# A change to a kernel

A Trainium2 kernel in raw Bass. Each change is traced through the code before it is run; then its result is given, and at the end why.

## The inputs

From the reference program:

~~~python
kernel_name = 'mk_metaformer_d1_conv_nhwc384_1a5eb8'
_drawn_inputs = setup_inputs
def setup_inputs(seed: int = 0):
    np.random.seed(seed)
    _w = jnp.asarray
    def _rec_inputs():
        import jax
        import jax.numpy as jnp
        _gk = jax.random.key(seed)
        x = -0.0005963 + 1.001 * jax.random.normal(jax.random.fold_in(_gk, 1), (8, 32, 32, 384), jnp.float32)
        return x
    x = _rec_inputs()
    def _L0_conv_setup():
        import jax, jax.numpy as jnp
        import numpy as np
        B, H, W, DIM = (8, 32, 32, 384)
        HEAD_DIM = 32
        NUM_HEADS = DIM // HEAD_DIM
        ATTN_DIM = NUM_HEADS * HEAD_DIM
        GP_NUM = 20
        key = jax.random.key(seed)
        k1, k2, k3, k4 = jax.random.split(key, 4)
        x = jax.random.normal(k1, (B, H, W, DIM), dtype=jnp.float32)
        W_qkv = jax.random.normal(k2, (DIM, 3 * ATTN_DIM), dtype=jnp.float32) * DIM ** (-0.5)
        gp_w = jax.random.normal(k3, (GP_NUM, DIM), dtype=jnp.float32) * DIM ** (-0.5)
        t_param = jnp.ones((1,), dtype=jnp.float32)
        W_proj = jax.random.normal(k4, (ATTN_DIM, DIM), dtype=jnp.float32) * ATTN_DIM ** (-0.5)
        return {'x': x, 'W_qkv': W_qkv, 'gp_w': gp_w, 't_param': t_param, 'W_proj': W_proj}
    _L0_conv_all = _L0_conv_setup()
    _L0_conv_in = {k: v for k, v in _L0_conv_all.items() if k in ('W_qkv', 'gp_w', 't_param', 'W_proj', )}
    del _L0_conv_all
    def _L0_ffn_setup():
        import jax, jax.numpy as jnp
        import numpy as np
        D_MODEL = 384
        D_FF = 1536
        key = jax.random.key(seed)
        k_x, k1, k2, k3, k4 = jax.random.split(key, 5)
        std = 0.02
        return {'x': jax.random.normal(k_x, (16, 2048, D_MODEL), dtype=jnp.float32), 'c_fc_1': std * jax.random.normal(k1, (1536, 32), dtype=jnp.float32), 'c_fc_2': std * jax.random.normal(k2, (1, 12), dtype=jnp.float32), 'c_proj_1': std * jax.random.normal(k3, (32, 1536), dtype=jnp.float32), 'c_proj_2': std * jax.random.normal(k4, (12, 1), dtype=jnp.float32)}
    _L0_ffn_all = _L0_ffn_setup()
    _L0_ffn_in = {k: v for k, v in _L0_ffn_all.items() if k in ('c_fc_1', 'c_fc_2', 'c_proj_1', 'c_proj_2', )}
    del _L0_ffn_all
    return {
        "x": x,
        "L0_conv_W_qkv": _L0_conv_in["W_qkv"],
        "L0_conv_gp_w": _L0_conv_in["gp_w"],
        "L0_conv_t_param": _L0_conv_in["t_param"],
        "L0_conv_W_proj": _L0_conv_in["W_proj"],
        "L0_ffn_c_fc_1": _L0_ffn_in["c_fc_1"],
        "L0_ffn_c_fc_2": _L0_ffn_in["c_fc_2"],
        "L0_ffn_c_proj_1": _L0_ffn_in["c_proj_1"],
        "L0_ffn_c_proj_2": _L0_ffn_in["c_proj_2"],
    }
def setup_inputs(seed=0):
    import zlib
    import numpy as np
    out = dict(_drawn_inputs(seed))
    spreads = {}
    factors = {'L0_conv_gp_w': 8.0,
     'L0_ffn_c_fc_1': 8.0,
     'L0_ffn_c_fc_2': 8.0,
     'L0_ffn_c_proj_1': 8.0,
     'L0_ffn_c_proj_2': 8.0}
    for name, (base, spread) in spreads.items():
        noise = np.random.default_rng([zlib.crc32(name.encode()), seed]).standard_normal(out[name].shape)
        drawn = base * np.exp(spread * noise) if base else spread * noise
        out[name] = jnp.asarray(drawn.astype(out[name].dtype))
    for name, factor in factors.items():
        out[name] = (out[name] * factor).astype(out[name].dtype)
    return out
~~~

## The kernel

This version passes the check below. Parts that the changes do not touch are left out, as marked.

~~~python
from contextlib import ExitStack
import concourse.bass as bass
from concourse import mybir
F32 = mybir.dt.float32
F32R = mybir.dt.float32r
ALU = mybir.AluOpType
ACT = mybir.ActivationFunctionType
X = mybir.AxisListType.X
P = 128
BATCH, TOK, DIM = 8, 1024, 384
HEAD_DIM, GP_NUM, FF = 32, 20, 1536
HEADS = DIM // HEAD_DIM
HG = P // HEAD_DIM
GROUPS = HEADS // HG
KC = DIM // P
TT = TOK // P
CH = 512
NC = TOK // CH
KRON = 32
KIN = DIM // KRON
FB = FF // P
NT = HG * TT
SCALE = float(HEAD_DIM) ** -0.5
SPLIT = 3 * HEAD_DIM
AUG = SPLIT + 2
def metaformer_layer(nc, x, w_qkv, w_proj, gp_blocks, t_param, fc1, fc2, p1, p2, out):
    x_t = x.rearrange("b (t p) c -> b t p c", p=P)
    out_t = out.rearrange("b (t p) c -> b t p c", p=P)
    with ExitStack() as ctx:
        def sb(name, shape, dt=F32):
            return ctx.enter_context(nc.sbuf_tensor(name, shape, dt))
        def sem(name):
            return ctx.enter_context(nc.semaphore(name))
        wqkv = sb("wqkv", [P, KC, 3 * DIM])
        wproj = sb("wproj", [P, KC, DIM])
        gpb = sb("gpb", [P, GROUPS, HG * GP_NUM])
        fc1_s = sb("fc1_s", [P, FF], F32R)
        fc2_row = sb("fc2_row", [P, DIM])
        p1_s = sb("p1_s", [P, FB, KRON])
        p2_s = sb("p2_s", [P, DIM])
        ident = sb("ident", [P, P])
        tpar = sb("tpar", [P, 8])
        x_in = sb("x_in", [P, 4, DIM])
        xn_t = sb("xn_t", [P, KC, TOK])
        attn_t = sb("attn_t", [P, GROUPS, TOK])
        y = sb("y", [P, 4, DIM])
        z = sb("z", [P, 4, KRON])
        z_s = sb("z_s", [P, CH], F32R)
        x_stats_s = sb("x_stats_s", [P, TT, 8])
        x_var = sb("x_var", [P, TT])
        x_rstd = sb("x_rstd", [P, TT])
        y_stats_s = sb("y_stats_s", [P, 4, 8])
        y_var = sb("y_var", [P, 4])
        y_rstd = sb("y_rstd", [P, 4])
        minus_half = sb("minus_half", [P, 4])
        eps1 = sb("eps1", [P, 1])
        eps2 = sb("eps2", [P, 4])
        src = sb("src", [P, TOK])
        hi = [sb(f"{n}_hi", [P, TOK], F32R) for n in ("q", "k", "g")]
        lo = [sb(f"{n}_lo", [P, TOK], F32R) for n in ("q", "k", "g")]
        gw = sb("gw", [P, NT, HEAD_DIM])
        gmax = sb("gmax", [P, NT])
        gsum = sb("gsum", [P, NT])
        grec = sb("grec", [P, NT])
        v_s = sb("v_s", [P, TOK])
        q_st = sb("q_st", [AUG, HG, TOK], F32R)
        k_st = sb("k_st", [AUG, HG, TOK], F32R)
        ga_st = sb("ga_st", [SPLIT, HG, TOK], F32R)
        gb_st = sb("gb_st", [SPLIT, HG, TOK], F32R)
        neg_max = sb("neg_max", [P, NT])
        row_sum = sb("row_sum", [P, NT])
        log_sum = sb("log_sum", [P, NT])
        neg_lse = sb("neg_lse", [P, NT])
        lse_hi = sb("lse_hi", [TT, P], F32R)
        lse_lo = sb("lse_lo", [TT, P], F32R)
        attn = sb("attn", [P, 2 * HG, TOK])
        csum = sb("csum", [P, 2, HG])
        crec = sb("crec", [P, 2, HG])
        vc = sb("vc", [P, 2, HG, HEAD_DIM])
        fc1_raw = attn[:, 4:6, :].rearrange("p a n -> p (a n)")[:, 0:FF]
        x_late = attn[:, 0:4, 0:DIM]
        k_src = attn[:, 2 * HG - 1, :]
        yn = attn[:, 0:4, CH:CH + DIM]
        mlp_part = attn[:, 6, CH:2 * CH]
        ps = ctx.enter_context(nc.psum_tensor("ps", [P, 8, CH], F32))
        def wide(slot):
            return ps[:, 2 * slot:2 * slot + 2, :].rearrange("p a n -> p (a n)")
        weights_in, t_in, ident_ok, const_ok = sem("weights_in"), sem("t_in"), sem("ident_ok"), sem("const_ok")
        t_neg, t_exp, t_act, t_dve, fc1_ok = sem("t_neg"), sem("t_exp"), sem("t_act"), sem("t_dve"), sem("fc1_ok")
        x_loaded = [sem("x_loaded0"), sem("x_loaded1")]
        x_stat, x_var_ok, x_rstd_ok, xn_ok = sem("x_stat"), sem("x_var_ok"), sem("x_rstd_ok"), sem("xn_ok")
        side_mm = [sem("side_mm0"), sem("side_mm1")]
        side_free = [sem("side_free0"), sem("side_free1")]
        split_hi, q_split, k_split, g_split = sem("split_hi"), sem("q_split"), sem("k_split"), sem("g_split")
        stacked = [sem(f"stacked{h}") for h in range(HG)]
# ... lines 96 to 98 left out
        lse_in = [sem(f"lse_in{h}") for h in range(HG)]
        st_mm, st_exp, gg_mm, a_ok, c_ok, vc_ok = sem("st_mm"), sem("st_exp"), sem("gg_mm"), sem("a_ok"), sem("c_ok"), sem("vc_ok")
        av_mm, av_ev = sem("av_mm"), sem("av_ev")
        y_in = [sem("y_loaded0"), sem("y_loaded1")]
        pj_mm, y_ok, y_stat, y_var_ok, y_rstd_ok, z_ok = sem("pj_mm"), sem("y_ok"), sem("y_stat"), sem("y_var_ok"), sem("y_rstd_ok"), sem("z_ok")
        z_tp, zh_ok, zl_ok = sem("z_tp"), sem("zh_ok"), sem("zl_ok")
        h_mm, h_ok, p_mm, p_ev, e_mm, out_ok = sem("h_mm"), sem("h_ok"), sem("p_mm"), sem("p_ev"), sem("e_mm"), sem("out_ok")
        stored = [sem("stored0"), sem("stored1")]
        dve_step, pool_step = sem("dve_step"), sem("pool_step")
        passed = {"sp": sem("sp_passed"), "pool": sem("pool_passed"), "dve": sem("dve_passed")}
        def stand_alone(engine, name):
            engine.sem_inc(passed[name], 1)
        def side_work(g, more):
            if g < GROUPS - 1:
                return [(0, "g", 0, 1), (1, "g", 1, 1), (2, "v", 0, 4), (6, "v", 1, 4), (10, "q", 0, 3),
                        (13, "q", 1, 3), (14, "lse", 0, 1), (17, "logit", 0, 1), (18, "logit", 1, 1),
                        (19, "k", 0, 3), (22, "lse", 1, 1), (23, "k", 1, 3), (30, "lse", 2, 1), (NT, "lse", 3, 1)]
            if more:
                return ([(0, "g", 0, 1), (1, "g", 1, 1), (2, "v", 0, 2), (4, "v", 1, 2), (5, "x", 0, 1)] +
                        [(6 + t, "x", t, 1) for t in range(1, TT)] +
                        [(14, "lse", 0, 1), (15, "q", 0, 2), (17, "q", 1, 2), (20, "logit", 0, 1),
                         (21, "logit", 1, 1), (22, "lse", 1, 1), (23, "k", 0, 3), (26, "k", 1, 3),
                         (30, "lse", 2, 1), (NT, "lse", 3, 1)])
            return [(0, "g", 0, 1), (1, "g", 1, 1), (2, "v", 0, 4), (6, "v", 1, 4), (14, "lse", 0, 1),
                    (22, "lse", 1, 1), (30, "lse", 2, 1), (NT, "lse", 3, 1)]
        FIRST = [(0, "x", t, 1) for t in range(TT)] + [(0, w, i, 1) for w in ("q", "logit", "k") for i in range(2)]
        PER_BATCH = [len(side_work(g, True)) for g in range(GROUPS)]
        BEFORE = [sum(PER_BATCH[:g]) for g in range(GROUPS)]
        def side_count(b, g, n):
            if b is None:
                return n // 2
            return len(FIRST) // 2 + b * (sum(PER_BATCH) // 2) + (BEFORE[g] + n) // 2
        def side_bank(b, g, n):
            return n % 2 if b is None else (BEFORE[g] + n) % 2
        def wait_side(engine, signal, b, g, more, what, part):
            work = FIRST if b is None else side_work(g, more)
            n = [w[1:3] for w in work].index((what, part))
            engine.wait_ge(signal[side_bank(b, g, n)], side_count(b, g, n) + 1)
        def run(engine, side, scores, products, post):
            for n, (_, what, part, _) in enumerate(FIRST):
                side(None, 0, True, n, what, part, 0)
            def batch(b, more):
                for g in range(GROUPS):
                    scores(b, g, more)
                    products(b, g, more)
                post(b, more)
            with engine.Fori(0, BATCH - 1) as b:
                batch(b, True)
            batch(BATCH - 1, False)
        def between(lag, i, side, b, g, more, u):
            for n, (at, what, part, length) in enumerate(side_work(g, more)):
                due = min(max(at + length - 1 + lag(what), 0), NT - 1) if at < NT else NT
                if due == i:
                    side(b, g, more, n, what, part, u + 1)
        block = ctx.enter_context(nc.Block())
        @block.sync
        def _(sp):
# ... lines 156 to 161 left out
            def halves(dram, b, c):
                return dram[b, 4 * c:4 * c + 4].rearrange("t p c -> p t c")
            def load_x(b, c):
                sp.dma_start((x_in, x_late)[c][:, :, :], halves(x_t, b, c)).then_inc(x_loaded[c], 16)
            def load_y(b, c):
                sp.wait_ge(stored[c], 16 * b + 1)
                stand_alone(sp, "sp")
                sp.dma_start((y, x_in)[c][:, :, :], halves(x_t, b, c)).then_inc(y_in[c], 16)
            def stack(parts, dst, h, signal):
                rows = slice(HEAD_DIM * h, HEAD_DIM * (h + 1))
                for r, part in enumerate(parts):
                    sp.dma_start(dst[HEAD_DIM * r:HEAD_DIM * (r + 1), h, :].bitcast(F32),
                                 part[rows, :].bitcast(F32)).then_inc(signal, 16)
            def stack_qk(h):
                stack((hi[0], hi[0], lo[0]), q_st, h, stacked[h])
                stack((hi[1], lo[1], hi[1]), k_st, h, stacked[h])
            def stack_g(h):
                stack((hi[2], hi[2], lo[2]), ga_st, h, g_stacked)
                stack((hi[2], lo[2], hi[2]), gb_st, h, g_stacked)
            def restack_qk(u, h):
                if h == 0:
                    sp.wait_ge(k_split, u + 1)
                    stand_alone(sp, "sp")
                sp.wait_ge(st_mm, u * NT * NC - NC * (HG - 1 - h) + 1)
                stand_alone(sp, "sp")
                stack_qk(h)
            def g_stacks_free(u):
                sp.wait_ge(g_split, u + 1)
                stand_alone(sp, "sp")
                sp.wait_ge(gg_mm, u * NT + 1)
                stand_alone(sp, "sp")
            def load_lse(b, g, more, h):
                wait_side(sp, side_free, b, g, more, "lse", h)
                stand_alone(sp, "sp")
                for r, part in enumerate((lse_hi, lse_lo)):
                    sp.dma_start(q_st[SPLIT + r:SPLIT + r + 1, h, :].bitcast(F32).rearrange("o (t n) -> o t n", n=P),
                                 part[:, :].bitcast(F32)).then_inc(lse_in[h], 16)
            for c in range(NC):
                load_x(0, c)
            sp.wait_ge(k_split, 1)
            for h in range(HG):
                stack_qk(h)
            def scores(b, g, more):
                u = b * GROUPS + g
                if g > 0:
                    restack_qk(u, 0)
                    if g == GROUPS - 1 and more:
                        sp.wait_ge(av_mm, (u * TT - 1) * NC)
                        stand_alone(sp, "sp")
                        load_x(b + 1, 1)
                    for h in range(1, HG):
                        restack_qk(u, h)
                g_stacks_free(u)
                stack_g(0)
                load_lse(b, g, more, 0)
                stack_g(1)
                stack_g(2)
                load_lse(b, g, more, 1)
                stack_g(3)
                load_lse(b, g, more, 2)
                if g == GROUPS - 2 and more:
                    sp.wait_ge(stored[1], 16 * b + 1)
                    stand_alone(sp, "sp")
                    load_x(b + 1, 0)
                if g == GROUPS - 1:
                    load_y(b, 0)
                    if more:
                        wait_side(sp, side_mm, b, g, more, "x", 3)
                        stand_alone(sp, "sp")
                    load_y(b, 1)
                load_lse(b, g, more, 3)
            def post(b, more):
                if more:
                    for h in range(HG):
                        restack_qk(b * GROUPS + GROUPS, h)
                for c in range(NC):
                    sp.wait_ge(out_ok, b * TT + 4 * c + 5)
                    stand_alone(sp, "sp")
                    sp.dma_start(halves(out_t, b, c), (y, x_in)[c][:, :, :]).then_inc(stored[c], 16)
            run(sp, lambda *a: None, scores, lambda *a: None, post)
            for c in range(NC):
                sp.wait_ge(stored[c], 16 * BATCH + 1)
        @block.gpsimd
        def _(pool):
            pool.memset(ident[:, :], 0.0).then_inc(pool_step, 1)
            pool.sem_inc(vc_ok, 1)
            pool.memset(minus_half[:, :], -0.5).then_inc(pool_step, 1)
            pool.memset(eps1[:, :], 1e-6).then_inc(pool_step, 1)
# ... lines 250 to 254 left out
            pool.wait_ge(weights_in, 16 * 7)
            pool.tensor_copy(fc1_s[:, :], fc1_raw[:, :]).then_inc(fc1_ok, 1)
            pool.wait_ge(fc1_ok, 1)
            pool.tensor_tensor(fc1_s[64:P, :], fc1_raw[64:P, :], fc1_s[64:P, :].bitcast(F32),
                               ALU.subtract).then_inc(fc1_ok, 1)
            pool.wait_ge(fc1_ok, 2)
            def x_inverse_std(b, t):
                n = b * TT + t + 1
                pool.wait_ge(x_stat, n)
                pool.tensor_tensor(x_var[:, t:t + 1], x_stats_s[:, t, 7:8], eps1[:, :], ALU.add).then_inc(x_var_ok, 1)
                pool.wait_ge(x_var_ok, n)
                pool.tensor_tensor(x_rstd[:, t:t + 1], x_var[:, t:t + 1], minus_half[:, 0:1],
                                   ALU.pow).then_inc(x_rstd_ok, 1)
            def split(i, whole, u, n, done):
                stand_alone(pool, "pool")
                pool.tensor_copy(hi[i][:, :], whole[:, :]).then_inc(split_hi, 1)
                pool.wait_ge(split_hi, u * 3 + n + 1)
                pool.tensor_tensor(lo[i][:, :], whole[:, :], hi[i][:, :].bitcast(F32), ALU.subtract).then_inc(done, 1)
            def prepare(b, g, more, u):
                for part in range(2):
                    wait_side(pool, side_free, b, g, more, "q", part)
                if b is not None:
                    for h in range(HG):
# ... lines 278 to 282 left out
                for part in range(2):
                    wait_side(pool, side_free, b, g, more, "k", part)
                split(1, k_src, u, 1, k_split)
            for t in range(TT):
                x_inverse_std(0, t)
            prepare(None, 0, True, 0)
            def scores(b, g, more):
                u = b * GROUPS + g
                for part in range(2):
                    wait_side(pool, side_free, b, g, more, "g", part)
                split(2, src, u, 2, g_split)
                if g == GROUPS - 1 and more:
                    for t in range(4, TT):
                        x_inverse_std(b + 1, t)
                if more or g < GROUPS - 1:
                    prepare(b, g, more, u + 1)
            def products(b, g, more):
                u = b * GROUPS + g
                for part in range(2):
                    wait_side(pool, side_free, b, g, more, "v", part)
                for m in range(TT):
                    pool.wait_ge(c_ok, u * TT + m + 1)
                    if m >= 2:
                        pool.wait_ge(av_mm, (u * TT + m - 1) * NC)
                    pool.tensor_tensor(vc[:, m % 2, :, :],
                                       v_s[:, m * P:(m + 1) * P].rearrange("p (h d) -> p h d", h=HG),
                                       crec[:, m % 2, :].unsqueeze(2).broadcast_to([P, HG, HEAD_DIM]),
                                       ALU.mult).then_inc(vc_ok, 1)
                    if g == GROUPS - 2 and more and 1 <= m <= 4:
                        x_inverse_std(b + 1, m - 1)
            def post(b, more):
                for c in range(NC):
                    n = b * NC + c
                    pool.wait_ge(y_stat, 4 * n + 4)
                    pool.tensor_tensor(y_var[:, :], y_stats_s[:, :, 7], eps2[:, :], ALU.add).then_inc(y_var_ok, 1)
                    pool.wait_ge(y_var_ok, n + 1)
                    pool.tensor_tensor(y_rstd[:, :], y_var[:, :], minus_half[:, :], ALU.pow).then_inc(y_rstd_ok, 1)
            run(pool, lambda *a: None, scores, products, post)
        @block.scalar
        def _(act):
# ... lines 323 to 328 left out
            def side(b, g, more, n, what, part, u):
                bank = side_bank(b, g, n)
                psb = ps[:, 6 + bank, :]
                half = slice(part * CH, (part + 1) * CH)
                if what == "logit":
                    if part == 1:
                        for w in range(2):
                            wait_side(act, side_free, b, g, more, "logit", w)
                        if b is None:
                            act.wait_ge(t_dve, 4)
                        act.activation(gw[:, :, 0:GP_NUM], gw[:, :, 0:GP_NUM], ACT.Exp,
                                       scale=tpar[:, 6:7]).then_inc(g_exp, 1)
                    return
                if what == "lse":
                    return
                act.wait_ge(side_mm[bank], side_count(b, g, n) + 1)
                if what == "x":
                    act.copy(xn_t[:, :, part * P:(part + 1) * P],
                             psb[:, 0:DIM].rearrange("p (k n) -> p k n", k=KC)).then_inc(side_free[bank], 1)
                elif what == "q":
                    if part == 0 and b is not None:
                        act.wait_ge(g_split, u)
                    act.mul(src[:, half], psb, SCALE).then_inc(side_free[bank], 1)
                elif what == "k":
                    act.copy(k_src[:, half], psb).then_inc(side_free[bank], 1)
                elif what == "v":
                    act.copy(v_s[:, half], psb).then_inc(side_free[bank], 1)
                elif what == "g":
                    if part == 0:
                        act.wait_ge(q_split, u)
                    act.copy(src[:, half], psb).then_inc(side_free[bank], 1)
            def take_output(b, g):
                act.wait_ge(av_mm, (b * GROUPS + g + 1) * TT * NC)
                act.copy(attn_t[:, g, :], wide(3)).then_inc(av_ev, 1)
            def scores(b, g, more):
                u = b * GROUPS + g
                for i in range(NT):
                    act.wait_ge(s_max, u * NT + i + 1)
                    act.activation(wide(i % 3), wide(i % 3), ACT.Exp, bias=neg_max[:, i:i + 1],
                                   accum_out=row_sum[:, i:i + 1]).then_inc(s_exp, 1)
                    if i == 0 and g > 0:
                        take_output(b, g - 1)
                    if i % TT == TT - 1:
                        h = i // TT
                        act.wait_ge(s_exp, u * NT + i + 1)
                        act.activation(log_sum[:, TT * h:TT * (h + 1)], row_sum[:, TT * h:TT * (h + 1)],
                                       ACT.Ln).then_inc(s_log, 1)
                    between(lambda what: 1 if what == "logit" else -1, i, side, b, g, more, u)
            def products(b, g, more):
                u = b * GROUPS + g
                for i in range(NT):
                    for c in range(NC):
                        act.wait_ge(st_mm, (u * NT + i) * NC + c + 2)
                        if i >= 2 * HG and i % HG == 0 and c == 0:
                            act.wait_ge(av_mm, (u * TT + i // HG - 1) * NC)
                        if i == 2 * HG - 1 and c == 0 and (more or g < GROUPS - 1):
                            act.wait_ge(k_split, u + 2)
                        act.activation(attn[:, i % (2 * HG), c * CH:(c + 1) * CH], ps[:, c, :],
                                       ACT.Exp).then_inc(st_exp, 1)
            def post(b, more):
                take_output(b, GROUPS - 1)
                act.preload_act_table(ACT.Gelu)
                for c in range(NC):
                    bc = b * NC + c
                    act.wait_ge(z_tp, bc + 1)
                    act.copy(z_s[0:KRON, :], ps[0:KRON, 0, :]).then_inc(zh_ok, 1)
                    act.copy(z_s[2 * KRON:3 * KRON, :], ps[0:KRON, 0, :]).then_inc(zh_ok, 1)
                    for f in range(FB):
                        act.wait_ge(h_mm, bc * FB + f + 1)
                        if f >= 2 * HG:
                            act.wait_ge(p_mm, bc * KC + f // 4 - 1)
                        act.activation(attn[:, f % (2 * HG), 0:CH], ps[:, 1 + f % 2, :], ACT.Gelu).then_inc(h_ok, 1)
                    act.wait_ge(p_mm, (bc + 1) * KC)
                    act.copy(mlp_part[:, :], ps[:, 3, :]).then_inc(p_ev, 1)
                act.preload_act_table_set("natural_log_exp_and_others")
            run(act, side, scores, products, post)
        @block.tensor
        def _(pe):
# ... lines 407 to 412 left out
            def side(b, g, more, n, what, part, u, step, steps):
                bank = side_bank(b, g, n)
                psb = ps[:, 6 + bank, :]
                if step == 0 and not (b is None and n < 2):
                    pe.wait_ge(side_free[bank], side_count(b, g, n))
                gn = 0 if b is None else (g + 1) % GROUPS
                if what == "x":
                    pe.wait_ge(xn_ok, (part + 1) if b is None else (b + 1) * TT + part + 1)
                    tile = (x_in, x_late)[part // 4][:, part % 4, :]
                    for k in range(KC):
                        mm = pe.transpose(psb[:, k * P:(k + 1) * P], tile[:, k * P:(k + 1) * P], ident[:, :])
                elif what in ("q", "k"):
                    if what == "q" and part == 0 and gn == 0 and step == 0:
                        for t in (TT - 2, TT - 1):
                            wait_side(pe, side_free, b, g, more, "x", t)
                    col = (what == "k") * DIM + gn * P
                    for k in range(KC * step // steps, KC * (step + 1) // steps):
                        mm = pe.matmul(psb, wqkv[:, k, col:col + P], xn_t[:, k, part * CH:(part + 1) * CH],
                                       start=(k == 0), stop=(k == KC - 1))
                elif what == "v":
                    for i in range(4 * step // steps, 4 * (step + 1) // steps):
                        t = 4 * part + i
                        for k in range(KC):
                            mm = pe.matmul(psb[:, i * P:(i + 1) * P], xn_t[:, k, t * P:(t + 1) * P],
                                           wqkv[:, k, 2 * DIM + g * P:2 * DIM + (g + 1) * P],
                                           start=(k == 0), stop=(k == KC - 1))
                elif what == "logit":
                    w = HG * GP_NUM
                    if part == 0:
                        for half in range(2):
                            wait_side(pe, side_free, b, g, more, "q", half)
                    for i in range(4):
                        t = 4 * part + i
                        mm = pe.matmul(psb[:, i * w:(i + 1) * w], src[:, t * P:(t + 1) * P], gpb[:, gn, :],
                                       start=True, stop=True)
                elif what == "g":
                    if part == 0:
                        pe.wait_ge(g_ok, u)
                    for i in range(4):
                        t = 4 * part + i
                        mm = pe.transpose(psb[:, i * P:(i + 1) * P],
                                          gw[:, HG * t:HG * (t + 1), :].rearrange("p h m -> p (h m)"), ident[:, :])
                elif what == "lse":
                    pe.wait_ge(lse_ok, (u - 1) * HG + part + 1)
                    mm = pe.transpose(psb[0:TT, 0:P], neg_lse[:, TT * part:TT * (part + 1)], ident[:, :])
                if step == steps - 1:
                    mm.then_inc(side_mm[bank], 1)
            def side_steps(b, g, more, i, u):
                for n, (at, what, part, length) in enumerate(side_work(g, more)):
                    if at <= i < at + length:
                        side(b, g, more, n, what, part, u + 1, i - at, length)
            def weigh_values(b, g, m, c):
                pe.wait_ge(vc_ok, (b * GROUPS + g) * TT + m + 2)
                for h in range(HG):
                    mm = pe.matmul(ps[HEAD_DIM * h:HEAD_DIM * (h + 1), 6 + c, :], vc[:, m % 2, h, :],
                                   attn[:, HG * (m % 2) + h, c * CH:(c + 1) * CH],
                                   start=(m == 0), stop=(m == TT - 1))
                mm.then_inc(av_mm, 1)
            def scores(b, g, more):
                u = b * GROUPS + g
                for i in range(NT):
                    h, t = i // TT, i % TT
                    if t == 0:
                        pe.wait_ge(stacked[h], (u + 1) * 6 * 16)
                    if i >= 3:
                        pe.wait_ge(s_exp, u * NT + i - 2)
                    elif g > 0 and i == 0:
                        pe.wait_ge(st_exp, u * NT * NC)
                    elif g > 0:
                        pe.wait_ge(a_ok, u * NT + i - 2)
                    for c in range(NC):
                        mm = pe.matmul(ps[:, 2 * (i % 3) + c, :], q_st[0:SPLIT, h, t * P:(t + 1) * P],
                                       k_st[0:SPLIT, h, c * CH:(c + 1) * CH], start=True, stop=True)
                    mm.then_inc(s_mm, 1)
                    if i == 1:
                        if g > 0:
                            for c in range(NC):
                                weigh_values(b, g - 1, TT - 1, c)
                            pe.wait_ge(av_ev, u + 1)
                        else:
                            pe.wait_ge(out_ok, b * TT + 1)
                        side_steps(b, g, more, 0, u)
                    if i >= 1:
                        side_steps(b, g, more, i, u)
                side_steps(b, g, more, NT, u)
            def products(b, g, more):
                u = b * GROUPS + g
                pe.wait_ge(s_exp, (u + 1) * NT)
                pe.wait_ge(g_stacked, (u + 1) * 6 * HG * 16)
                def transposed(i):
                    m, h = i // HG, i % HG
                    if m == 0:
                        pe.wait_ge(lse_in[h], (u + 1) * 32)
                    for c in range(NC):
                        if i >= 1:
                            pe.wait_ge(st_exp, (u * NT + i - 1) * NC + c + 1)
                        pe.matmul(ps[:, c, :], k_st[:, h, m * P:(m + 1) * P], q_st[:, h, c * CH:(c + 1) * CH],
                                  start=True, stop=True).then_inc(st_mm, 1)
                def group_weights(i):
                    m, h = i // HG, i % HG
                    if i >= 2:
                        pe.wait_ge(a_ok, u * NT + i - 1)
                    for c in range(NC):
                        mm = pe.matmul(ps[:, 2 + NC * (i % 2) + c, :], ga_st[:, h, m * P:(m + 1) * P],
                                       gb_st[:, h, c * CH:(c + 1) * CH], start=True, stop=True)
                    mm.then_inc(gg_mm, 1)
                transposed(0)
                for i in range(NT):
                    if i + 1 < NT:
                        transposed(i + 1)
                    group_weights(i)
                    m, h = i // HG, i % HG
                    if m > 0 and h >= 2:
                        if m == 1 and h == 2:
                            for n in (len(side_work(g, more)) - 2, len(side_work(g, more)) - 1):
                                pe.wait_ge(side_free[side_bank(b, g, n)], side_count(b, g, n) + 1)
                        weigh_values(b, g, m - 1, h - 2)
            def post(b, more):
                def project(c):
                    for i in range(4):
                        t = 4 * c + i
                        for k in range(KC):
                            mm = pe.matmul(ps[:, 4 * c + i, 0:DIM], attn_t[:, k, t * P:(t + 1) * P], wproj[:, k, :],
                                           start=(k == 0), stop=(k == KC - 1))
                        mm.then_inc(pj_mm, 1)
                def transpose_z(c):
                    pe.wait_ge(z_ok, b * NC + c + 1)
                    for i in range(4):
                        mm = pe.transpose(ps[0:KRON, 0, i * P:(i + 1) * P], z[:, i, :], ident[:, :])
                    mm.then_inc(z_tp, 1)
                def mlp(c):
                    bc = b * NC + c
                    pe.wait_ge(zh_ok, 2 * (bc + 1))
                    pe.wait_ge(zl_ok, 2 * (bc + 1))
                    def mlp_out(r):
                        pe.wait_ge(h_ok, bc * FB + 4 * r + 4)
                        for j in range(4):
                            f = 4 * r + j
                            mm = pe.matmul(ps[KRON * j:KRON * (j + 1), 3, :], p1_s[:, f, :],
                                           attn[:, f % (2 * HG), 0:CH], start=(r == 0), stop=(r == FB // 4 - 1))
                        mm.then_inc(p_mm, 1)
                    for f in range(FB):
                        if f >= 2:
                            pe.wait_ge(h_ok, bc * FB + f - 1)
                        pe.matmul(ps[:, 1 + f % 2, :], fc1_s[:, f * P:(f + 1) * P], z_s[:, :],
                                  start=True, stop=True).then_inc(h_mm, 1)
                        if f % 4 == 1 and f > 4:
                            mlp_out(f // 4 - 1)
                    mlp_out(FB // 4 - 1)
                def spread(c):
                    pe.wait_ge(p_ev, b * NC + c + 1)
                    for i in range(4):
                        pe.matmul(ps[:, 4 + i, 0:DIM], mlp_part[:, i * P:(i + 1) * P], p2_s[:, :],
                                  start=True, stop=True).then_inc(e_mm, 1)
                for c in range(NC):
                    weigh_values(b, GROUPS - 1, TT - 1, c)
                pe.wait_ge(av_ev, (b + 1) * GROUPS + 1)
                project(0)
                project(1)
                transpose_z(0)
                mlp(0)
                transpose_z(1)
                pe.wait_ge(y_ok, b * TT + 8)
                spread(0)
                mlp(1)
                pe.wait_ge(out_ok, b * TT + 5)
                spread(1)
            for n, (_, what, part, _) in enumerate(FIRST):
                side(None, 0, True, n, what, part, 0, 0, 1)
            run(pe, lambda *a: None, scores, products, post)
        @block.vector
        def _(dve):
            dve.memset(k_st[SPLIT:AUG, :, :].bitcast(F32), 1.0).then_inc(const_ok, 1)
            dve.sem_inc(out_ok, 1)
            dve.wait_ge(t_in, 16)
            dve.tensor_scalar(tpar[:, 7:8], tpar[:, 0:1], -1.0, None, ALU.mult).then_inc(t_neg, 1)
            dve.wait_ge(t_neg, 1)
            dve.tensor_tensor(tpar[:, 1:2], tpar[:, 0:1], tpar[:, 7:8], ALU.min).then_inc(t_dve, 1)
            dve.wait_ge(t_act, 1)
            dve.scalar_tensor_tensor(tpar[:, 4:5], tpar[:, 0:1], 0.0, tpar[:, 3:4], ALU.max, ALU.add).then_inc(t_dve, 1)
            dve.wait_ge(t_dve, 2)
            dve.tensor_scalar(tpar[:, 5:6], tpar[:, 4:5], SCALE, None, ALU.mult).then_inc(t_dve, 1)
            dve.wait_ge(t_dve, 3)
            dve.reciprocal(tpar[:, 6:7], tpar[:, 5:6]).then_inc(t_dve, 1)
            steps = {"first": TT + 3, "batch": TT + GROUPS * 3 + NC * 9, "base": 0, "n": 0}
            def mark(ins):
                steps["n"] += 1
                ins.then_inc(dve_step, 1)
            def settle():
                dve.wait_ge(dve_step, steps["base"] + steps["n"])
            def step(ins):
                mark(ins)
                settle()
            def x_tile(t):
                return (x_in, x_late)[t // 4][:, t % 4, :]
            def x_stats(b, t):
                if t % 4 == 0:
                    dve.wait_ge(x_loaded[t // 4], 16 * (b + 1))
                step(dve.bn_stats(x_stats_s[:, t, 0:6], x_tile(t)))
                stand_alone(dve, "dve")
                dve.bn_aggr(x_stats_s[:, t, 6:8], x_stats_s[:, t, 0:6]).then_inc(x_stat, 1)
            def norm_x(b, t):
                dve.wait_ge(x_rstd_ok, b * TT + t + 1)
                dve.tensor_scalar(x_tile(t), x_tile(t), x_stats_s[:, t, 6:7], x_rstd[:, t:t + 1],
                                  ALU.subtract, ALU.mult).then_inc(xn_ok, 1)
            def side(b, g, more, n, what, part, u):
                bank = side_bank(b, g, n)
                psb = ps[:, 6 + bank, :]
                if what == "x":
                    if b is None:
                        x_stats(0, part)
                        norm_x(0, part)
                elif what == "logit":
                    dve.wait_ge(side_mm[bank], side_count(b, g, n) + 1)
                    w = NT // 2
                    logits = psb[:, 0:w * GP_NUM].rearrange("p (a m) -> p a m", m=GP_NUM)
                    step(dve.tensor_reduce(gmax[:, w * part:w * (part + 1)], logits, X, ALU.max))
                    dve.tensor_tensor(gw[:, w * part:w * (part + 1), 0:GP_NUM], logits,
                                      gmax[:, w * part:w * (part + 1)].unsqueeze(2).broadcast_to([P, w, GP_NUM]),
                                      ALU.subtract).then_inc(side_free[bank], 1)
                elif what == "k" and part == 0:
                    dve.wait_ge(g_exp, u + 1)
                    step(dve.tensor_reduce(gsum[:, :], gw[:, :, 0:GP_NUM], X, ALU.add))
                    dve.reciprocal(grec[:, :], gsum[:, :]).then_inc(g_rec, 1)
                elif what == "lse":
                    dve.wait_ge(side_mm[bank], side_count(b, g, n) + 1)
                    if part > 0:
                        dve.wait_ge(lse_in[part - 1], u * 32)
                    dve.tensor_copy(lse_hi[:, :], psb[0:TT, 0:P]).then_inc(lse_hi_ok, 1)
                    dve.wait_ge(lse_hi_ok, (u - 1) * HG + part + 1)
                    dve.tensor_tensor(lse_lo[:, :], psb[0:TT, 0:P], lse_hi[:, :].bitcast(F32),
                                      ALU.subtract).then_inc(side_free[bank], 1)
            def scores(b, g, more):
                u = b * GROUPS + g
                def lse(h):
                    cols = slice(TT * h, TT * (h + 1))
                    dve.wait_ge(s_log, u * HG + h + 1)
                    dve.tensor_tensor(neg_lse[:, cols], neg_max[:, cols], log_sum[:, cols],
                                      ALU.subtract).then_inc(lse_ok, 1)
                for i in range(NT):
                    dve.wait_ge(s_mm, u * NT + i + 1)
                    dve.tensor_reduce(neg_max[:, i:i + 1], wide(i % 3), X, ALU.max, negate=True).then_inc(s_max, 1)
                    if i % TT == 2 and i > TT:
                        lse(i // TT - 1)
                    if g == GROUPS - 1 and more:
                        if 6 <= i <= 9:
                            x_stats(b + 1, i - 2)
                        if 8 <= i <= 11:
                            norm_x(b + 1, i - 4)
                    between(lambda what: 2 if what == "k" else 0, i, side, b, g, more, u)
                lse(HG - 1)
                between(lambda what: 0, NT, side, b, g, more, u)
            def products(b, g, more):
                u = b * GROUPS + g
                def inverse_sums(m):
                    dve.wait_ge(a_ok, u * NT + HG * (m + 1))
                    if m >= 2:
                        dve.wait_ge(vc_ok, u * TT + m)
                    dve.reciprocal(crec[:, m % 2, :], csum[:, m % 2, :]).then_inc(c_ok, 1)
                for i in range(NT):
                    m, h = i // HG, i % HG
                    dve.wait_ge(st_exp, (u * NT + i + 1) * NC)
                    dve.wait_ge(gg_mm, u * NT + i + 2)
                    a = attn[:, i % (2 * HG), :]
                    dve.tensor_tensor_reduce(a, wide(1 + i % 2), a, 1.0, 1e-8, ALU.mult, ALU.add,
                                             csum[:, m % 2, h:h + 1]).then_inc(a_ok, 1)
                    if m > 0 and h == 0:
                        inverse_sums(m - 1)
                    if g == GROUPS - 2 and more and h == 2:
                        if 1 <= m <= 4:
                            x_stats(b + 1, m - 1)
                        if 2 <= m <= 5:
                            norm_x(b + 1, m - 2)
                inverse_sums(TT - 1)
            def post(b, more):
                def residual(c):
                    bc = b * NC + c
                    yt = (y, x_in)[c]
                    dve.wait_ge(y_in[c], 16 * (b + 1))
                    for i in range(4):
                        dve.wait_ge(pj_mm, bc * 4 + i + 1)
                        dve.tensor_tensor(yt[:, i, :], ps[:, 4 * c + i, 0:DIM], yt[:, i, :], ALU.add).then_inc(y_ok, 1)
                    for i in range(4):
                        dve.wait_ge(y_ok, bc * 4 + i + 1)
                        mark(dve.bn_stats(y_stats_s[:, i, 0:6], yt[:, i, :]))
                    settle()
                    stand_alone(dve, "dve")
                    for i in range(4):
                        dve.bn_aggr(y_stats_s[:, i, 6:8], y_stats_s[:, i, 0:6]).then_inc(y_stat, 1)
                    dve.wait_ge(y_stat, bc * 4 + 4)
                    for i in range(4):
                        mark(dve.scalar_tensor_tensor(yn[:, i, :], yt[:, i, :], y_stats_s[:, i, 6:7], fc2_row[:, :],
                                                      ALU.subtract, ALU.mult))
                    settle()
                    step(dve.tensor_reduce(z[:, :, :], yn[:, :, :].rearrange("p i (j l) -> p i j l", l=KIN),
                                           X, ALU.add))
                    dve.wait_ge(y_rstd_ok, bc + 1)
                    dve.tensor_tensor(z[:, :, :], z[:, :, :], y_rstd[:, :].unsqueeze(2).broadcast_to([P, 4, KRON]),
                                      ALU.mult).then_inc(z_ok, 1)
                def split_z(c):
                    bc = b * NC + c
                    dve.wait_ge(zh_ok, 2 * (bc + 1))
                    for r in (1, 3):
                        dve.tensor_tensor(z_s[KRON * r:KRON * (r + 1), :], ps[0:KRON, 0, :],
                                          z_s[0:KRON, :].bitcast(F32), ALU.subtract).then_inc(zl_ok, 1)
                def output(c):
                    yt = (y, x_in)[c]
                    for i in range(4):
                        dve.wait_ge(e_mm, b * TT + 4 * c + i + 1)
                        dve.tensor_tensor(yt[:, i, :], ps[:, 4 + i, 0:DIM], yt[:, i, :], ALU.add).then_inc(out_ok, 1)
                residual(0)
                split_z(0)
                residual(1)
                split_z(1)
                output(0)
                output(1)
# ... lines 729 to 731 left out
            def batch(b, more):
                steps["base"], steps["n"] = steps["first"] + b * steps["batch"], 0
                for g in range(GROUPS):
                    scores(b, g, more)
                    products(b, g, more)
                post(b, more)
# ... lines 738 to 741 left out
def kernel(x, L0_conv_W_qkv, L0_conv_gp_w, L0_conv_t_param, L0_conv_W_proj,
# ... lines 743 to 746 left out
    def rows(w):
        w = np.asarray(w)
        return np.ascontiguousarray(w.reshape(-1, P, w.shape[1]).transpose(1, 0, 2))
# ... lines 750 to 756 left out
    arrays = {
# ... lines 758 to 762 left out
        "fc1": np.ascontiguousarray(np.tile(np.asarray(L0_ffn_c_fc_1).T, (4, 1))),
        "fc2": np.ascontiguousarray(np.broadcast_to(np.tile(np.asarray(L0_ffn_c_fc_2)[0], KRON), (P, DIM))),
# ... lines 765 to 768 left out
    args = [nc.dram_tensor(name, a.shape, mybir.dt.from_np(a.dtype), kind="ExternalInput").ap()
            for name, a in arrays.items()]
    args.append(nc.dram_tensor("out", (BATCH, TOK, DIM), F32, kind="ExternalOutput").ap())
# ... lines 772 to 775 left out
~~~

## The check

Each version is built for the chip and then run in the instruction-level simulator with its race detector on. The run must end, and the outputs must be finite and agree with the reference within bounds. A version can fail by a data race, a semaphore race, a deadlock, NaN or inf, wrong values, a read of memory that it has not written, or a refusal by the build. The simulator fills memory that was never written with NaN and refuses most reads of bytes that still belong to an earlier tile.

## Change 1, to the kernel above

~~~diff
--- before.py
+++ after.py
@@ -16,6 +16,9 @@
 TT = TOK // P
 CH = 512
 NC = TOK // CH
+RING = 10
+PIECES = 4
+PW = TOK // PIECES
 KRON = 32
 KIN = DIM // KRON
 FB = FF // P
@@ -43,7 +46,6 @@
         x_in = sb("x_in", [P, 4, DIM])
         xn_t = sb("xn_t", [P, KC, TOK])
         attn_t = sb("attn_t", [P, GROUPS, TOK])
-        y = sb("y", [P, 4, DIM])
         z = sb("z", [P, 4, KRON])
         z_s = sb("z_s", [P, CH], F32R)
         x_stats_s = sb("x_stats_s", [P, TT, 8])
@@ -73,13 +75,14 @@
         neg_lse = sb("neg_lse", [P, NT])
         lse_hi = sb("lse_hi", [TT, P], F32R)
         lse_lo = sb("lse_lo", [TT, P], F32R)
-        attn = sb("attn", [P, 2 * HG, TOK])
+        attn = sb("attn", [P, RING, TOK])
         csum = sb("csum", [P, 2, HG])
         crec = sb("crec", [P, 2, HG])
         vc = sb("vc", [P, 2, HG, HEAD_DIM])
         fc1_raw = attn[:, 4:6, :].rearrange("p a n -> p (a n)")[:, 0:FF]
-        x_late = attn[:, 0:4, 0:DIM]
-        k_src = attn[:, 2 * HG - 1, :]
+        x_late = attn[:, 2:6, 0:DIM]
+        k_src = attn[:, RING - 1, :]
+        y = attn[:, 2 * HG:RING, :].rearrange("p a n -> p (a n)")[:, 0:4 * DIM].rearrange("p (i n) -> p i n", n=DIM)
         yn = attn[:, 0:4, CH:CH + DIM]
         mlp_part = attn[:, 6, CH:2 * CH]
         ps = ctx.enter_context(nc.psum_tensor("ps", [P, 8, CH], F32))
@@ -206,7 +209,7 @@
                 if g > 0:
                     restack_qk(u, 0)
                     if g == GROUPS - 1 and more:
-                        sp.wait_ge(av_mm, (u * TT - 1) * NC)
+                        sp.wait_ge(av_mm, (u * TT - 1) * PIECES)
                         stand_alone(sp, "sp")
                         load_x(b + 1, 1)
                     for h in range(1, HG):
@@ -224,13 +227,15 @@
                     stand_alone(sp, "sp")
                     load_x(b + 1, 0)
                 if g == GROUPS - 1:
-                    load_y(b, 0)
                     if more:
                         wait_side(sp, side_mm, b, g, more, "x", 3)
                         stand_alone(sp, "sp")
                     load_y(b, 1)
                 load_lse(b, g, more, 3)
             def post(b, more):
+                sp.wait_ge(av_mm, (b + 1) * GROUPS * TT * PIECES)
+                stand_alone(sp, "sp")
+                load_y(b, 0)
                 if more:
                     for h in range(HG):
                         restack_qk(b * GROUPS + GROUPS, h)
@@ -303,7 +308,7 @@
                 for m in range(TT):
                     pool.wait_ge(c_ok, u * TT + m + 1)
                     if m >= 2:
-                        pool.wait_ge(av_mm, (u * TT + m - 1) * NC)
+                        pool.wait_ge(av_mm, (u * TT + m - 1) * PIECES)
                     pool.tensor_tensor(vc[:, m % 2, :, :],
                                        v_s[:, m * P:(m + 1) * P].rearrange("p (h d) -> p h d", h=HG),
                                        crec[:, m % 2, :].unsqueeze(2).broadcast_to([P, HG, HEAD_DIM]),
@@ -350,6 +355,8 @@
                         act.wait_ge(g_split, u)
                     act.mul(src[:, half], psb, SCALE).then_inc(side_free[bank], 1)
                 elif what == "k":
+                    if b is not None and g == 0:
+                        act.wait_ge(stored[0], 16 * b + 1)
                     act.copy(k_src[:, half], psb).then_inc(side_free[bank], 1)
                 elif what == "v":
                     act.copy(v_s[:, half], psb).then_inc(side_free[bank], 1)
@@ -358,7 +365,7 @@
                         act.wait_ge(q_split, u)
                     act.copy(src[:, half], psb).then_inc(side_free[bank], 1)
             def take_output(b, g):
-                act.wait_ge(av_mm, (b * GROUPS + g + 1) * TT * NC)
+                act.wait_ge(av_mm, (b * GROUPS + g + 1) * TT * PIECES)
                 act.copy(attn_t[:, g, :], wide(3)).then_inc(av_ev, 1)
             def scores(b, g, more):
                 u = b * GROUPS + g
@@ -379,11 +386,11 @@
                 for i in range(NT):
                     for c in range(NC):
                         act.wait_ge(st_mm, (u * NT + i) * NC + c + 2)
-                        if i >= 2 * HG and i % HG == 0 and c == 0:
-                            act.wait_ge(av_mm, (u * TT + i // HG - 1) * NC)
-                        if i == 2 * HG - 1 and c == 0 and (more or g < GROUPS - 1):
+                        if i >= RING and (i - RING) % HG == 0 and c == 0:
+                            act.wait_ge(av_mm, (u * TT + (i - RING) // HG + 1) * PIECES)
+                        if i == RING - 1 and c == 0 and (more or g < GROUPS - 1):
                             act.wait_ge(k_split, u + 2)
-                        act.activation(attn[:, i % (2 * HG), c * CH:(c + 1) * CH], ps[:, c, :],
+                        act.activation(attn[:, i % RING, c * CH:(c + 1) * CH], ps[:, c, :],
                                        ACT.Exp).then_inc(st_exp, 1)
             def post(b, more):
                 take_output(b, GROUPS - 1)
@@ -461,12 +468,16 @@
                 for n, (at, what, part, length) in enumerate(side_work(g, more)):
                     if at <= i < at + length:
                         side(b, g, more, n, what, part, u + 1, i - at, length)
-            def weigh_values(b, g, m, c):
-                pe.wait_ge(vc_ok, (b * GROUPS + g) * TT + m + 2)
+            def weigh_values(b, g, more, m, p):
+                if m == 0 and p == 0:
+                    for n in (len(side_work(g, more)) - 2, len(side_work(g, more)) - 1):
+                        pe.wait_ge(side_free[side_bank(b, g, n)], side_count(b, g, n) + 1)
+                if p == 0:
+                    pe.wait_ge(vc_ok, (b * GROUPS + g) * TT + m + 2)
                 for h in range(HG):
-                    mm = pe.matmul(ps[HEAD_DIM * h:HEAD_DIM * (h + 1), 6 + c, :], vc[:, m % 2, h, :],
-                                   attn[:, HG * (m % 2) + h, c * CH:(c + 1) * CH],
-                                   start=(m == 0), stop=(m == TT - 1))
+                    mm = pe.matmul(wide(3)[HEAD_DIM * h:HEAD_DIM * (h + 1), p * PW:(p + 1) * PW], vc[:, m % 2, h, :],
+                                   attn[:, (HG * m + h) % RING, p * PW:(p + 1) * PW],
+                                   start=(m == 0 and p % 2 == 0), stop=(m == TT - 1 and p % 2 == 1))
                 mm.then_inc(av_mm, 1)
             def scores(b, g, more):
                 u = b * GROUPS + g
@@ -486,8 +497,8 @@
                     mm.then_inc(s_mm, 1)
                     if i == 1:
                         if g > 0:
-                            for c in range(NC):
-                                weigh_values(b, g - 1, TT - 1, c)
+                            for p in range(PIECES):
+                                weigh_values(b, g - 1, True, TT - 1, p)
                             pe.wait_ge(av_ev, u + 1)
                         else:
                             pe.wait_ge(out_ok, b * TT + 1)
@@ -517,16 +528,19 @@
                                        gb_st[:, h, c * CH:(c + 1) * CH], start=True, stop=True)
                     mm.then_inc(gg_mm, 1)
                 transposed(0)
+                ahead = 1
                 for i in range(NT):
-                    if i + 1 < NT:
-                        transposed(i + 1)
                     group_weights(i)
-                    m, h = i // HG, i % HG
-                    if m > 0 and h >= 2:
-                        if m == 1 and h == 2:
-                            for n in (len(side_work(g, more)) - 2, len(side_work(g, more)) - 1):
-                                pe.wait_ge(side_free[side_bank(b, g, n)], side_count(b, g, n) + 1)
-                        weigh_values(b, g, m - 1, h - 2)
+                    n = i - HG - 2
+                    if n >= 0 and n % PIECES > 0:
+                        weigh_values(b, g, more, n // PIECES, n % PIECES)
+                    while ahead < min(i + (2 if i < 2 else 3), NT):
+                        transposed(ahead)
+                        ahead += 1
+                    if n >= 0 and n % PIECES == 0:
+                        weigh_values(b, g, more, n // PIECES, 0)
+                for n in range(NT - HG - 2, NT - HG):
+                    weigh_values(b, g, more, n // PIECES, n % PIECES)
             def post(b, more):
                 def project(c):
                     for i in range(4):
@@ -564,8 +578,8 @@
                     for i in range(4):
                         pe.matmul(ps[:, 4 + i, 0:DIM], mlp_part[:, i * P:(i + 1) * P], p2_s[:, :],
                                   start=True, stop=True).then_inc(e_mm, 1)
-                for c in range(NC):
-                    weigh_values(b, GROUPS - 1, TT - 1, c)
+                for p in range(PIECES):
+                    weigh_values(b, GROUPS - 1, more, TT - 1, p)
                 pe.wait_ge(av_ev, (b + 1) * GROUPS + 1)
                 project(0)
                 project(1)
@@ -673,7 +687,7 @@
                     m, h = i // HG, i % HG
                     dve.wait_ge(st_exp, (u * NT + i + 1) * NC)
                     dve.wait_ge(gg_mm, u * NT + i + 2)
-                    a = attn[:, i % (2 * HG), :]
+                    a = attn[:, i % RING, :]
                     dve.tensor_tensor_reduce(a, wide(1 + i % 2), a, 1.0, 1e-8, ALU.mult, ALU.add,
                                              csum[:, m % 2, h:h + 1]).then_inc(a_ok, 1)
                     if m > 0 and h == 0:
~~~

### Trace

1. Hunks in order.
- `RING = 10`, `PIECES = 4`, `PW = 256` are new.
- The buffer `y` goes; `attn` grows from 8 to 10 slots.
- `x_late` moves to slots 2:6, `k_src` to slot 9, and `y` becomes a view of slots 8:10. `fc1_raw` stays at 4:6, `yn` at 0:4, `mlp_part` at 6.
- sync: the `av_mm` wait is scaled by PIECES; `load_y(b, 0)` moves to `post` behind a full `av_mm` wait.
- gpsimd: the `vc` reuse wait is rescaled.
- scalar: a `stored[0]` wait precedes the k copy at g = 0; the `take_output` wait is rescaled; exp output goes to `i % RING` with new waits.
- tensor: `weigh_values` works in four 256-column pieces over banks 6 and 7, with new start/stop; the products loop is reordered; callers are adapted.
- vector: `a` is indexed by `i % RING`.

2. Space, in bytes per partition.
- Weights, from wqkv to tpar: 13824+4608+960+6144+1536+1536+1536+512+32 = 30688.
- x_in, xn_t, attn_t: +30720 = 61408. z and z_s: +2560 = 63968. Statistics and constants: +516 = 64484.
- src, hi and lo: +28672 = 93156. gw, the three g vectors and v_s: +8576 = 101732. The four stacks: +65536 = 167268.
- Row vectors and lse: +1536 = 168804. attn: +40960 = 209764. csum, crec, vc: +1088 = 210852.
- The Trainium skill's page on SBUF gives about 208 KiB usable. It fits with about 2,000 left, which small-tile padding does not obviously consume.

3. Who else uses the bytes of the moved views at the start?
- `fc1_raw` flattens slots 4 and 5 and takes 0:1536: slot 4 columns 0:1024 and slot 5 columns 0:512.
- The new `x_late = attn[:, 2:6, 0:DIM]` covers columns 0:384 of slots 2, 3, 4 and 5. The two share slot 4 columns 0:384 and slot 5 columns 0:384, on all 128 partitions. Previously `x_late` was slots 0:4 and shared nothing.

4. Is the first load of `x_late` ordered against `fc1_raw`?
- The writer is `for c in range(NC): load_x(0, c)`; at c = 1 it issues `sp.dma_start((x_in, x_late)[c][:, :, :], ...)`. `load_x` contains no wait, and the next printed wait, `sp.wait_ge(k_split, 1)`, comes after it.
- The readers are on gpsimd: `pool.wait_ge(weights_in, 16 * 7)`, then `pool.tensor_copy(fc1_s[:, :], fc1_raw[:, :])`, then the subtract over `fc1_raw[64:P, :]`. They signal `fc1_ok` 1 and 2, and every printed wait on `fc1_ok` is gpsimd's own.
- So both the DMA that fills `fc1_raw` and these two reads meet the x load without a printed order. If x lands first, the weights overwrite tiles 6 and 7 of x; if last, `fc1_s` takes x values.

5. Does something downstream close it?
- `norm_x` waits for `x_rstd_ok`, which gpsimd raises only after `pool.wait_ge(fc1_ok, 2)`. That orders the vector write of x tiles after the fc1 reads, but not the DMA write, issued earlier.
- The Trainium skill's DMA page says queue position does not order two DMAs; only the completion semaphore does. Issuing both from sync would therefore not help.
- sync's lines 156 to 161 are left out. A wait there that follows gpsimd's two reads, such as one for `fc1_ok` at 2, would close this; the old disjoint layout needed none.

6. Does the ring deadlock?
- i = 0: `group_weights(0)`, then transposed(1). i = 2: transposed(3) and (4).
- i = 6: n = 0, transposed(8), then piece 0 of m = 0, behind `vc_ok`. That `vc_ok` needs vector's i = 4, which needs `gg_mm` for i = 4, already issued.
- i = 9: piece 3 of m = 0 comes before transposed(11). transposed(11) waits for exp 10, which waits for `av_mm` at (u*8+1)*4, just reached.
- i = 13: piece 3 of m = 1 precedes transposed(15), which needs exp 14. At i = 31 n = 25, and the tail issues 26 and 27, completing m = 6. `scores` or `post` adds m = 7, giving 32 increments per group. No cycle.

7. Are ring slots reused safely?
- Exp 10 to 13 take slots 0 to 3, which m = 0 read; exp 14 to 17 take 4 to 7, which m = 1 read; exp 18 takes slot 8 behind m = 2, whose slots are 8, 9, 0, 1. Each block matches its threshold.
- m = 7 uses slots 8, 9, 0, 1. The later `load_x(b + 1, 1)` waits for m = 6 of the preceding group, whose slots are 4 to 7. Slots 2 to 5 are then free; this explains the move and is sound.

8. `k_src` and `y`.
- Exp 9 waits for `k_split` at u + 2 before taking slot 9.
- The k copy of group g follows m = 7 of the previous group, since its matmuls are issued after those weigh_values calls.
- `y` is filled after all `av_mm` of the batch. Its next overwriter is the k copy at g = 0, behind `stored[0]` at 16b + 1, and exp 8 follows on the same engine. GELU uses slots 0 to 7. The store waits for `out_ok` from `post`, so this adds no cycle.

9. PSUM pieces.
- At m = 0, p = 0 starts and clears bank 6 in quadrant h. p = 1 does not start, finds its bits clear and overwrites. p = 2 and 3 repeat this in bank 7.
- By the skill's PSUM page this is the legal idiom of one clear with disjoint columns. The bank waits for the last two lse side jobs precede p = 0 of m = 0. Values hold.
- The `vc` wait (u*8+m-1)*4 covers m - 2.

10. Weighing. The steady loop, the space and the PSUM flags hold. The overlap of steps 3 to 5 is met in the prologue, before any score, and on any schedule the detector sees unordered accesses. Wrong values could follow, but the race is the earlier finding. The one doubt is a hidden `fc1_ok` wait in the unseen sync lines. The forecast is a data race on attn slots 4 and 5 between the first `x_late` load and `fc1_raw`.

Verdict before the run: it fails with a data race (chance of passing: 6 in 100).

### Result

The version failed with a data race.

~~~text
RaceCondition: Single-core race (core 0)
WRITE(attn) without proper synchronization with prior op WRITE(attn) that updates weights_in to 64, but this WRITE only waited on weights_in >= 0. Both are SDMA packets (numbered per (queue, engine) ring, over the whole run, in the order their producers registered them): prior is packets on HWDGE queue of SP (qSPDynamicHW) engines 0,1,2,3,4,5,6,7,8,9,10,11,12,13,14,15 (#4 on engine 0); current is packets on HWDGE queue of SP (qSPDynamicHW) engines 0,1,2,3,4,5,6,7,8,9,10,11,12,13,14,15 (#9 on engine 0): same ring (engine 0), but no packet from #4 up to (not including) #9 carries DMB or WB, and  [cut]
Prior Instruction I-56 :  SP DMACopy out=[dt.float32@attn_set+4096:[[10240, 128], [1, 1536]]] in=[dt.float32@fc1_set:[[1536, 128], [1, 1536]]] queue=qSPDynamicHW mode=Copy oob_is_err=True cce_op=AluOpType.bypass single_packet=False ant_dge_precooked=True  update:S[weights_in]+=16
Current Instruction I-63 :  SP DMACopy out=[dt.float32@attn_set+2048:[[10240, 128], [1024, 4], [1, 384]]] in=[dt.float32@x_set+196608:[[384, 128], [49152, 4], [1, 384]]] queue=qSPDynamicHW mode=Copy oob_is_err=True cce_op=AluOpType.bypass single_packet=False ant_dge_precooked=True  update:S[x_loaded1]+=16
~~~

## Trying a fix

Steps 3 and 4 found it. I-56, prior, raises `weights_in` to 64 and fills `attn` from element 4096, slot 4; I-63, current, loads `x_late` from 2048, slot 2, having waited for 0. The message is cut. Disjoint slots for `fc1_raw` cure DMA and gpsimd reads alike.

~~~diff
--- before.py
+++ after.py
@@ -80,5 +80,5 @@
         crec = sb("crec", [P, 2, HG])
         vc = sb("vc", [P, 2, HG, HEAD_DIM])
-        fc1_raw = attn[:, 4:6, :].rearrange("p a n -> p (a n)")[:, 0:FF]
+        fc1_raw = attn[:, 6:8, :].rearrange("p a n -> p (a n)")[:, 0:FF]
         x_late = attn[:, 2:6, 0:DIM]
         k_src = attn[:, RING - 1, :]
~~~

Slots 6 and 7 meet neither `x_late` at 2:6 nor `k_src` at 9 nor `y` at 8:10. Exp 6 and 7 first write them after `k_split`, which gpsimd raises after its `fc1_raw` reads. Space and counts stay. The left-out weight DMA likely uses the name `fc1_raw`. The remaining risk is a second fault hidden in the ring, the `stored[0]` wait or the PSUM pieces; a recount finds them ordered, so a pass is likely. Chance of passing: 86 in 100.

The patched version passed the check.

The pass confirms that the patch cures the fault by giving `fc1_raw` bytes that `x_late` does not touch; it was not run on a chip. It adds no wait and gives up neither the ring nor the `y` view. The guess that the left-out weight DMA uses the name `fc1_raw` is borne out by this pass. The ring, the `stored[0]` wait and the PSUM pieces passed with it, not alone. No other printed line had to change for the pass.

## Why change 1 failed

The deciding rule is the one that step 5 uses, in its exact form: a DMA's write after an earlier DMA's write is not ordered by a shared queue or engine, so the second DMA has to be issued by an engine that knows the first one complete, as a rule behind a wait that follows, directly or through other engines, from the first one's completion semaphore. Before the change no wait was needed, because `x_late` was `attn[:, 0:4, 0:DIM]` and shared no byte with `fc1_raw`.

A chip would be exposed too: weights that land after x spoil x tiles 6 and 7, and x that lands after the weights but before gpsimd's reads corrupts `fc1_s` (not run).

The trace in hindsight. The forecast was right. Step 3 decided it by intersecting the two views, and step 4 by finding `load_x` without a wait. Step 5 says of any two DMAs that queue position does not order them, which is too wide: within one ring a later write does come after an earlier read. For the two writes here it holds.

Steps 4, 5 and 10 left open a `fc1_ok` wait in the unseen sync lines. The message settles that for the two writes. The hazard with gpsimd's reads, also in step 4, was not reported by itself; in the patched version it cannot arise from this x load, since the views are disjoint.

To carry over. When a view into a shared buffer is moved, intersect its new range with every other view of that buffer, start-up staging for weights included. For each overlap in which one side writes, find what orders the accesses, as a rule a semaphore wait, because a shared DMA queue orders neither a write nor a read after an earlier write.
